# A change to a kernel

A Trainium2 kernel in raw Bass. Each change is traced through the code before it is run; then its result is given, and at the end why.

## The inputs

The reference program's inputs, by name, type and shape:

~~~text
x: float32 [2, 256, 256]
ctx_1024: float32 [2, 4096, 256]
mask_BxS2_bk0: bool [2, 4096]
mask_BxS2_ik0: int32 [2, 4096]
L0_xattn_Wq: float32 [256, 256]
L0_xattn_bq: float32 [256]
L0_xattn_Wk: float32 [256, 256]
L0_xattn_bk: float32 [256]
L0_xattn_Wv: float32 [256, 256]
L0_xattn_bv: float32 [256]
L0_xattn_Wo: float32 [256, 256]
L0_xattn_bo: float32 [256]
L0_attn_scale1: float32 [256]
L0_attn_scale2: float32 [256]
L0_attn_gamma: float32 [256]
L0_attn_qkv_w: float32 [768, 256]
L0_attn_proj_w: float32 [256, 256]
L0_attn_proj_b: float32 [256]
L0_attn_conv1_w: float32 [512, 256]
L0_attn_conv1_b: float32 [512]
L0_attn_conv2_w: float32 [256, 512]
L0_attn_conv2_b: float32 [256]
L0_ffn_w1_w: float32 [1024, 256]
L0_ffn_w1_s: float32 [1024]
L0_ffn_w2_w: float32 [1024, 256]
L0_ffn_w2_s: float32 [1024]
L0_ffn_h1_w: float32 [1024, 1024]
L0_ffn_h1_s: float32 [1024]
L0_ffn_h2_w: float32 [1024, 1024]
L0_ffn_h2_s: float32 [1024]
L0_ffn_w3_w: float32 [256, 1024]
L0_ffn_w3_s: float32 [256]
L1_xattn_Wq: float32 [256, 256]
L1_xattn_bq: float32 [256]
L1_xattn_Wk: float32 [256, 256]
L1_xattn_bk: float32 [256]
L1_xattn_Wv: float32 [256, 256]
L1_xattn_bv: float32 [256]
L1_attn_Wq: float32 [256, 256]
L1_attn_Wk: float32 [256, 256]
L1_attn_Wv: float32 [256, 256]
L1_attn_gamma: float32 [1]
L1_ffn_gate_w: float32 [8, 256]
L1_ffn_w_gate: float32 [8, 128, 256]
L1_ffn_w_up: float32 [8, 128, 256]
L1_ffn_w_down: float32 [8, 256, 128]
L2_xattn_Wq: float32 [256, 256]
L2_xattn_bq: float32 [256]
L2_xattn_Wk: float32 [256, 256]
L2_xattn_bk: float32 [256]
L2_xattn_Wv: float32 [256, 256]
L2_xattn_bv: float32 [256]
L2_attn_W_k: float32 [256, 256]
L2_attn_W_v: float32 [256, 256]
L2_attn_W_o: float32 [256, 256]
L2_ffn_router_w: float32 [256, 8]
L2_ffn_router_b: float32 [8]
L2_ffn_routed_w1: float32 [8, 256, 128]
L2_ffn_routed_w3: float32 [8, 256, 128]
L2_ffn_routed_w2: float32 [8, 128, 256]
L2_ffn_shared_w1: float32 [2, 256, 128]
L2_ffn_shared_w3: float32 [2, 256, 128]
L2_ffn_shared_w2: float32 [2, 128, 256]
L3_xattn_q_w: float32 [256, 256]
L3_xattn_q_b: float32 [256]
L3_xattn_k_w: float32 [256, 256]
L3_xattn_k_b: float32 [256]
L3_xattn_v_w: float32 [256, 256]
L3_xattn_v_b: float32 [256]
L3_attn_Wq: float32 [256, 256]
L3_attn_Wk: float32 [256, 256]
L3_attn_Wv: float32 [512, 256]
L3_attn_Wg: float32 [512, 256]
L3_attn_Wo: float32 [256, 512]
L3_attn_gnorm_w: float32 [128]
L3_ffn_wq: float32 [256, 256]
L3_ffn_bq: float32 [256]
L3_ffn_wk: float32 [256, 256]
L3_ffn_bk: float32 [256]
L3_ffn_wv: float32 [256, 256]
L3_ffn_bv: float32 [256]
L3_ffn_wo: float32 [256, 256]
L3_ffn_bo: float32 [256]
L3_ffn_ln1_g: float32 [256]
L3_ffn_ln1_b: float32 [256]
L3_ffn_ln2_g: float32 [256]
L3_ffn_ln2_b: float32 [256]
L3_ffn_wr: float32 [256, 8]
L3_ffn_w1: float32 [8, 256, 1024]
L3_ffn_b1: float32 [8, 1024]
L3_ffn_w2: float32 [8, 1024, 256]
L3_ffn_b2: float32 [8, 256]
~~~

## The kernel

This version passes the check below. Parts that the changes do not touch are left out, as marked.

~~~python
import itertools
from contextlib import ExitStack
import numpy as np
import concourse.bass as bass
from concourse import mybir
ALU = mybir.AluOpType
ACT = mybir.ActivationFunctionType
F32 = mybir.dt.float32
BF16 = mybir.dt.bfloat16
U8 = mybir.dt.uint8
I32 = mybir.dt.int32
AX = mybir.AxisListType.X
T = 512
# ... lines 14 to 17 left out
PACK = {
    "c": [("ident", 128), ("triu", 128), ("iota8", 32), ("ones", 128)],
    "s0": [("Wq", 512), ("Wk", 512), ("Wv", 512), ("Wo", 512), ("bq", 2), ("bk", 2), ("bv", 2), ("bo", 256)],
    "s1": [("qkv", 1536), ("proj", 512), ("conv1", 1024), ("conv2", 1024), ("s1", 2), ("s2", 2),
           ("gamma", 256), ("pb", 256), ("c1b", 4), ("c2b", 256), ("bd16", 128)],
    "s2": [("w1", 2048), ("w2", 2048), ("w3", 2048), ("w1s", 8), ("w2s", 8), ("h1s", 8), ("h2s", 8), ("w3s", 256)],
    "s2h": [(f"h{i}", 1024) for i in range(16)],
    "s3": [("Wq", 512), ("Wk", 512), ("Wv", 512), ("bq", 2), ("bk", 2), ("bv", 256)],
    "s4": [("Wq", 512), ("Wk", 512), ("Wv", 512), ("gamma", 1)],
    "s5": [("gate", 16), ("esel", 1024)] + [(f"{k}{e}", 256) for e in range(8) for k in ("g", "u", "d")],
    "s6": [("Wq", 512), ("Wk", 512), ("Wv", 512), ("bq", 2), ("bk", 2), ("bv", 256)],
# ... lines 29 to 35 stand in the diff
            ("g1", 2), ("b1n", 2), ("g2", 256), ("b2n", 256), ("wr", 16), ("b1", 64), ("b2", 256), ("dsel", 128),
            ("iota", 128)],
    "s11e": [(f"{k}{e}", 2048) for e in range(8) for k in ("w1_", "w2_")],
}
def places():
    at, where, span = 0, {}, {}
    for stage, entries in PACK.items():
        start = at
        for name, cols in entries:
            where[stage, name] = (at - start, cols)
# ... lines 46 to 48 left out
WHERE, SPAN, TOTAL = places()
class Silent:
    def then_inc(self, *a):
        return self
    def op(self, *a, **k):
        return self
    wait_ge = dma_start = matmul = transpose = activation = copy = mul = op
    tensor_scalar = tensor_tensor = tensor_copy = tensor_reduce = reciprocal = op
    memset = bn_stats = bn_aggr = scalar_tensor_tensor = op
class Program:
    def __init__(self, name, e, semaphore, at):
        self.name, self.e, self.semaphore, self.at = name, e, semaphore, at
        self.count, self.seen, self.latest = {}, {}, None
    def inc(self, what, *point, by=1):
        what = f"{self.name}_{what}"
        self.count[what] = self.count.get(what, 0) + by
        assert self.at.get(point, (what,))[0] == what, point
        self.latest = self.at[point] = (what, self.count[what])
        return self.semaphore(what), by
    def lands(self, what, *point):
        return self.inc(what, *point, by=16)
    def end(self, stage):
        self.at["end", self.name, stage] = self.latest
    def wait_ge(self, *points):
        need = {}
        for p in points:
            if p is None:
                continue
            what, value = self.at.get(p, (None, 0))
            assert what or type(self.e) is Silent, p
            if value > max(self.seen.get(what, 0), need.get(what, 0)):
                need[what] = value
        for what, value in need.items():
            self.seen[what] = value
            self.e.wait_ge(self.semaphore(what), value)
    def wait_last(self):
        what, value = self.latest
# ... lines 86 to 88 left out
class Banks:
    def __init__(self, has):
        self.has, self.busy, self.rings = has, {}, []
    def ring(self, *slots):
        self.rings.append(Ring(self, slots))
        return self.rings[-1]
# ... lines 95 to 98 left out
    def of(self, *use):
        return self.has.get(use, (0, 1))
class Ring:
    def __init__(self, banks, slots):
        self.banks, self.slots, self.i = banks, slots, 0
    def take(self, use, *gone):
        slot = self.slots[self.i % len(self.slots)]
        self.i += 1
        before = [p for b in slot for p in self.banks.busy.get(b, ())]
        for b in slot:
            self.banks.busy[b] = gone
        assert self.banks.has.setdefault(use, slot) == slot, use
        return slot[0], before
def mm(te, o, pairs, first=True, final=True):
    n = len(pairs)
    for k, (l, r) in enumerate(pairs):
        last = te.matmul(o, l, r, start=first and k == 0, stop=final and k == n - 1, skip_group_check=True)
    return last
def mat(a, kt):
    return a.rearrange("p (k o) -> p k o", k=kt)
def tok(i):
    return slice(i * 128, i * 128 + 128)
def up8(a):
    return a.unsqueeze(2).to_broadcast([128, 4, 8])
def perceiver(nc, pack, x_in, ctx_n, ctx_t, mask0, mask1, rows9, out):
    with ExitStack() as ctx:
        def sb(name, shape, dt=F32):
            return ctx.enter_context(nc.sbuf_tensor(name, shape, dt))
        PS = ctx.enter_context(nc.psum_tensor("PS", [128, 8, 512], F32))
        CT = sb("CT", [128, 2, 8192])
        CN = sb("CN", [128, 64, 256])
        X = sb("X", [128, 4, 256])
        H = sb("H", [128, 4, 256])
        HT = sb("HT", [128, 2, 512])
        CST = sb("CST", [128, SPAN["c"][1]])
        SM = sb("SM", [128, 1200])
        AR = sb("AR", [128, 15640])
        CNf = CN[:].rearrange("p a b -> p (a b)")
        CTf = CT[:].rearrange("p a b -> p (a b)")
        Hf = H[:].rearrange("p a b -> p (a b)")
# ... lines 139 to 143 left out
        def view(base, off, *shape):
            n = int(np.prod(shape))
            a = base[:, off:off + n]
            if len(shape) == 2:
                a = a.rearrange("p (a b) -> p a b", b=shape[1])
            if len(shape) == 3:
                a = a.rearrange("p (a b c) -> p a b c", b=shape[1], c=shape[2])
            if len(shape) == 4:
                a = a.rearrange("p (a b c d) -> p a b c d", b=shape[1], c=shape[2], d=shape[3])
            return a
# ... lines 154 to 156 left out
        def sm(*shape):
            n = int(np.prod(shape))
            a = view(SM, sm_at[0], *shape)
            sm_at[0] += n
            assert sm_at[0] < 1150
            return a
        def placed(stage, base, off, first=None, end=None):
# ... lines 164 to 168 left out
            got = {}
# ... lines 170 to 178 left out
        banks = Banks(has)
        PB = banks.ring((0,), (1,), (2,), (3,), (4,), (5,))
        def bank(*use):
            return PS[:, banks.of(*use)[0], :]
# ... lines 183 to 196 left out
        def norm_dve(dv, s, src, dst, mv, rs, *points, name="h"):
            ve = dv.e
            dv.wait_ge(*points)
# ... lines 200 to 206 left out
        def stats_dve(dv, s, src, st, mv, i, name, *points):
            dv.wait_ge(*points)
            dv.e.bn_stats(st[:, i, :], src[:, i, :]).then_inc(*dv.inc("norm", name + "_st", s, i))
            dv.wait_ge((name + "_st", s, i))
            dv.e.bn_aggr(mv[:, i, :], st[:, i, :]).then_inc(*dv.inc("norm", name + "_mv", s, i))
        def norm_act(ac, s, rs, name="h"):
# ... lines 213 to 218 left out
        def rms_act(ac, s, name, src, junk, ss, rs, *points):
            for i in range(4):
                ac.wait_ge(*points[i])
                ac.e.activation(junk[:, i, :], src[:, i, :], ACT.Square, accum_out=ss[:, i:i + 1]).then_inc(
# ... lines 223 to 225 left out
        def rms_dve(dv, s, name, src, dst, ss, rs):
# ... lines 227 to 231 left out
            for i in range(4):
                dv.wait_ge((name + "_rs", s))
                ve.tensor_scalar(dst[:, i, :], src[:, i, :], rs[:, i:i + 1], None, ALU.mult).then_inc(
                    *dv.inc("norm", name, s, i))
        def turn_pe(pe, s, name, src, rows, gone):
            for i in range(4):
                b, before = PB.take((name, s, i), *gone(i))
                pe.wait_ge(*before, (rows, s, i), ("cst",))
                pe.e.transpose(PS[:, b, 0:128], src[:, i, 0:128], ident)
                pe.e.transpose(PS[:, b, 128:256], src[:, i, 128:256], ident).then_inc(
                    *pe.inc("turned", name + "_ps", s, i))
        def turn_out(pr, s, name, dst, which):
            for i in range(which, 4, 2):
                pr.wait_ge((name + "_ps", s, i))
                copy = pr.e.copy if which else pr.e.tensor_copy
                copy(dst[:, :, tok(i)], bank(name, s, i)[:, 0:256].rearrange("p (k t) -> p k t", k=2)).then_inc(
                    *pr.inc("turn", name, s, i))
        def turn_all(pe, s, name, src, rows):
            turn_pe(pe, s, name, src, rows, lambda i: [(name, s, i)])
        def add_row_pool(pl, s, row, *points):
            for i in range(4):
                pl.wait_ge(*points)
                pl.e.tensor_tensor(X[:, i, :], X[:, i, :], row, ALU.add).then_inc(*pl.inc("row", "row", s, i))
        def add_x_dve(dv, s, i, use, *points):
            dv.wait_ge(*points)
            dv.e.tensor_tensor(X[:, i, :], bank(*use)[:, 0:256], X[:, i, :], ALU.add).then_inc(*dv.inc("x", "x", s, i))
# ... lines 258 to 268 stand in the diff
        md9 = nc.dram_tensor("mask_row", (2, KEYS), BF16, kind="Internal").ap()
        KEY_JOBS = [(b, m, c) for b in range(2) for m in range(2) for c in range(8)]
        JOBS = {}
# ... lines 272 to 278 stand in the diff
                upto[kind] += 1
        assert upto == {"k": 32, "v": 32}, upto
        def job_halves(kind, n):
            if kind == "k":
                b2, m, c = KEY_JOBS[n]
                s0 = b2 * KEYS + c * 512
                return [(slice(0, 512), [(Wk9[:, kt, tok(m)], CT[:, kt, s0:s0 + 512])], kt == 0, kt == 1)
# ... lines 286 to 310 stand in the diff
                ac.wait_ge(("job_ps", kind, n), ("stored", kind, n - 2) if n > 1 else ("v_ones",))
                ac.e.copy(v[:, :, :, 0:16], ps.rearrange("p (y h r) -> p y h r", y=2, r=16)).then_inc(
                    *ac.inc("keys", "job", kind, n))
        def jobs_act(ac, jobs):
            for kind, n in jobs:
                job_act(ac, kind, n)
# ... lines 317 to 323 stand in the diff
            pl.wait_last()
            ge.tensor_tensor(r, r, p[:, 0, :], ALU.subtract).then_inc(*pl.inc("split", "rest", 9, n))
            pl.wait_last()
            ge.tensor_copy(p[:, 1, :], r).then_inc(*pl.inc("split", "p1", 9, n))
            pl.wait_last()
            ge.tensor_tensor(p[:, 2, :], r, p[:, 1, :], ALU.subtract).then_inc(*pl.inc("split", "p2", 9, n))
# ... lines 330 to 337 left out
        def jobs_pool(pl, place, *points):
            for kind, n in JOBS[place]:
                if kind == "k":
                    pl.wait_ge(*points)
                job_pool(pl, kind, n)
        def job_sp(sp, kind, n):
            if kind == "k":
                b2, m, c = KEY_JOBS[n]
                sp.wait_ge(("p2", 9, n))
                sp.e.dma_start(kd9[:, b2, m * 128:m * 128 + 128, c * 512:c * 512 + 512].rearrange("s p t -> p s t"),
                               KP9[n % 2]).then_inc(*sp.lands(f"k_out{n % 2}", "stored", kind, n))
            else:
                sp.wait_ge(("job", kind, n))
                sp.e.dma_start(vd9[:, n // 16, n % 16, :], VS9[n % 2]).then_inc(
                    *sp.lands(f"v_out{n % 2}", "stored", kind, n))
        def jobs_sp(sp, *places):
            for place in places:
                for kind, n in JOBS[place]:
                    job_sp(sp, kind, n)
# ... lines 357 to 398 left out
        def xattn(s, W, scale, places, masked):
            sm_begin()
            rs_n, st, mv = sm(4), sm(4, 6), sm(4, 2)
            Wq, Wk, Wv = (mat(W[k], 2) for k in ("Wq", "Wk", "Wv"))
# ... lines 403 to 405 left out
            OT, CX = HT, Hf.rearrange("p (k t) -> p k t", k=2)
# ... lines 407 to 411 left out
            def pe_part(pe):
# ... lines 413 to 451 left out
                src, Wf, ready = OT, Wv, [("ot", s, i) for i in range(4)]
                if project:
# ... lines 454 to 458 left out
                    src, Wf, ready = CX, mat(W["Wo"], 2), [("cx", s, m) for m in range(2)]
# ... lines 460 to 499 left out
                        ve.tensor_reduce(mxc[:, i, c:c + 1], o, AX, ALU.max).then_inc(*dv.inc("score", "mxc", s, i, c))
# ... lines 501 to 683 left out
                ve.tensor_copy(KV1[:, i, 256:512], bank("kv", 1, i)[:, 256:512]).then_inc(*dv.inc("proj", "v", 1, i))
# ... lines 685 to 690 left out
                ve.tensor_copy(c, ps[:, 128:129]).then_inc(*dv.inc("mixed", "ksum", 1, b2, m))
# ... lines 692 to 697 left out
                ve.tensor_scalar(t, ps[:, 256:512], 1e-6, None, ALU.add).then_inc(*dv.inc("mixed", "den", 1, b2, m))
# ... lines 699 to 708 left out
                ve.tensor_tensor(y, y, HB1[:, i, :], ALU.add).then_inc(*dv.inc("proj", "yh", 1, i))
# ... lines 710 to 749 left out
            ge.tensor_tensor(W1["pb"], W1["pb"], W1["gamma"], ALU.mult).then_inc(*pl.inc("row", "pbg", 1))
# ... lines 751 to 753 left out
                ge.tensor_tensor(HB1[:, i, :], H[:, i, :], W1["pb"], ALU.add).then_inc(*pl.inc("row", "hb", 1, i))
# ... lines 755 to 765 left out
        for name, cols in PACK["s2"]:
# ... lines 767 to 979 left out
        def logits_dve(dv, s, lg, row=None):
# ... lines 981 to 1122 left out
        COLS = (0, 1, 2, 0, 1, 0)
# ... lines 1124 to 1139 left out
        def split_done(*key):
            return [("p0", *key), ("p1", *key), ("p2", *key)]
# ... lines 1142 to 1155 left out
        def attention(s, QP, KP, VP, CTX, PT, RC, dsel, scale, ready, AO=None, BD=None, free=None):
            P1, ST = banks.ring((0,), (1,)), banks.ring((2, 3, 4, 5))
            R = len(PT)
# ... lines 1159 to 1188 left out
            def dve_part(dv):
                ve = dv.e
                for what, u in attention_steps():
# ... lines 1192 to 1195 left out
                    if what == "fold":
                        ps, r = bank("fold", s, u), RC[:, u % 2, :]
# ... lines 1198 to 1230 left out
        def values_dve(dv, s, VP, row=None):
# ... lines 1232 to 1235 left out
                    dv.e.tensor_copy(by_head(VP[:, n, :]), p).then_inc(*dv.inc("proj", "v", s, n))
# ... lines 1237 to 1251 left out
        def pe_7(pe):
# ... lines 1253 to 1260 left out
            for g in range(4):
                pe.wait_ge(("sq", 7, g))
                te.matmul(PS[:, banks.of("q", 7, g)[0], :], W7["nsel"], SQ7[:, g, :], start=False, stop=True,
                          skip_group_check=True).then_inc(*pe.inc("proj", "n_ps", 7, g))
# ... lines 1265 to 1296 left out
        def act_7(ac):
# ... lines 1298 to 1303 left out
            for g in range(4):
                ac.wait_ge(("qp", 7, g))
                ac.e.activation(KP7[:, g, :], bank("q", 7, g), ACT.Identity, scale=W7["rows"][:, 2:3],
                                bias=W7["rows"][:, 3:4]).then_inc(*ac.inc("proj", "kp", 7, g))
# ... lines 1308 to 1319 left out
        def sync_7(sp):
            se = sp.e
            after(sp, 7)
            se.dma_start(*w8_load).then_inc(*sp.lands("w8", "w", 8))
# ... lines 1324 to 1338 left out
        def dve_8(dv):
# ... lines 1340 to 1356 left out
            ve.tensor_reduce(den8, R8, AX, ALU.add).then_inc(*dv.inc("route", "den", 8))
# ... lines 1358 to 1363 left out
        def act_8(ac):
# ... lines 1365 to 1368 left out
            ac.e.activation(ex8, ex8, ACT.Exp).then_inc(*ac.inc("route", "ex", 8))
# ... lines 1370 to 1376 left out
        def sync_8(sp):
            after(sp, 8)
            sp.e.dma_start(*w8_late).then_inc(*sp.lands("w8b", "late", 8))
            jobs_sp(sp, "b8")
            for q in range(4):
                sp.wait_ge(*[("stored", "v", n) for n in range(16)])
                sp.e.dma_start(CNf[:, 2304 * q:2304 * q + 2304], vd9[:, 0, 4 * q:4 * q + 4, :]).then_inc(
# ... lines 1384 to 1390 stand in the diff
        o = 12288
        RT9 = [view(AR, o + 512 * k, 512) for k in range(2)]
        CX9 = [view(AR, o + 1024 + 256 * k, 256) for k in range(2)]
# ... lines 1394 to 1456 stand in the diff
                pe.wait_ge(*before, *ht_all(9))
                mm(te, PS[:, b, :], [(Wq9[:, kt, tok(m)], HT[:, kt, :]) for kt in range(2)]).then_inc(
# ... lines 1459 to 1465 stand in the diff
                    turn_rows(n)
# ... lines 1467 to 1499 stand in the diff
            ve = dv.e
            after(dv, 9)
            ve.tensor_copy(IDB9, ident).then_inc(*dv.inc("fill", "idb", 9))
            ve.memset(MM9, 0.0).then_inc(*dv.inc("fill", "mm0", 9))
            dv.wait_ge(("mm0", 9))
# ... lines 1505 to 1516 stand in the diff
                dv.wait_ge(("mm_hi", 9, n))
                ve.tensor_tensor(MM9[:, a, :, 98], mxs9[:, a, :], MM9[:, a, :, 97], ALU.subtract).then_inc(
                    *dv.inc("best", "mm_lo", 9, n))
            def turn_rows(n):
# ... lines 1521 to 1530 stand in the diff
                    best(n, k)
                if what == "best_rows":
                    best_rows(n)
                if what == "turn_rows":
# ... lines 1535 to 1541 stand in the diff
                        x = X[:, 2 * b2 + i, 16 * h:16 * h + 16]
                        dv.wait_ge(("ri", 9, n), ("row", 9, 3))
                        ve.scalar_tensor_tensor(out=x, in0=ps[:, i, 0:16], scalar=ri9[:, n, i:i + 1], in1=x, op0=ALU.mult,
                                                op1=ALU.add).then_inc(*dv.inc("mixed", "fin", 9, n))
                    if h == 15:
                        x_done(dv, 9, 2 * b2, ("fin", 9, n))
                        x_done(dv, 9, 2 * b2 + 1, ("fin", 9, n))
            dv.end(9)
        def act_9(ac):
            ae = ac.e
            begin_act(ac, 9, s9_rs)
            warm(ac, ACT.Exp)
# ... lines 1554 to 1574 stand in the diff
                split_p2_pool(pl, (9, "q", m), QP9[:, 2, m, :], RT9[m], QP9[:, 1, m, :])
            pl.wait_last()
            add_row_pool(pl, 9, W9["bv"], *h_all(9))
            for place in ("b9", "s9", "heads"):
                jobs_pool(pl, place)
            pl.end(9)
        W10, w10_load = placed("s10", CNf, 0)
        def sync_9(sp):
            se = sp.e
            def fetch(n, *points):
                b2, h = HEADS[n]
                k = n % 4
                out = [("stored", "k", 16 * b2 + 8 * (h // 8) + c) for c in range(8)]
                for r, part in enumerate(ROWS):
                    sp.wait_ge(*out, *points)
                    se.dma_start(KSL[k][16 * r:16 * r + 16], kd9[part, b2, 16 * h:16 * h + 16, :]).then_inc(
                        *sp.lands(f"fetch{k}", "fetched", n))
                sp.wait_ge(("mask_out",))
                se.dma_start(KSL[k][96:97], md9[b2:b2 + 1, :]).then_inc(*sp.lands(f"fetch{k}", "fetched", n))
                if n < 4:
# ... lines 1595 to 1623 stand in the diff
        sm_begin()
        s10_rs = sm(4)
        ss10, rr10 = sm(4, 4), sm(4, 4)
        RQ, RK = view(CTf, 0, 2, 512), view(CTf, 1024, 2, 512)
# ... lines 1628 to 1635 left out
        def two(a):
            return a.rearrange("p (b t) -> p b t", b=2)
        def pe_10(pe):
# ... lines 1639 to 1657 left out
            for b2, h in bh:
# ... lines 1659 to 1664 left out
                z.then_inc(*pe.inc("score", "at_ps", 10, b2, h))
            for i in range(4):
# ... lines 1667 to 1672 left out
                z.then_inc(*pe.inc("mixed", "o_ps", 10, i))
# ... lines 1674 to 1686 left out
        def dve_10(dv):
# ... lines 1688 to 1691 left out
            for n, (a, s, dst, sc, m) in enumerate(turned10):
                dv.wait_ge(("ra_ps", n), ("rot", n - 1) if n else None)
                ve.tensor_tensor(two(tA), two(bank("ra", n)), cos, ALU.mult).then_inc(*dv.inc("rotate", "ra", n))
                dv.wait_ge(("rb_ps", n))
                ve.tensor_tensor(two(tB), two(bank("rb", n)), sin, ALU.mult).then_inc(*dv.inc("rotate", "rb", n))
# ... lines 1697 to 1699 left out
                ve.tensor_scalar(dst[:, m, :], tA, sc, None, ALU.mult).then_inc(*dv.inc("rotate", "rot", n))
            for b2, h in bh:
                dv.wait_ge(("at_ps", 10, b2, h))
                ve.tensor_tensor(AT10[:, 4 * b2 + h, :].rearrange("p (j t) -> p j t", j=2),
                                 bank("at", 10, b2, h).rearrange("p (j t) -> p j t", j=2), dec10[:, :, h, :],
                                 ALU.mult).then_inc(*dv.inc("score", "at", 10, b2, h))
# ... lines 1706 to 1731 left out
        def act_10(ac):
            ae = ac.e
# ... lines 1734 to 1910 left out
                ve.tensor_tensor(QP11[:, g, cols], QP11[:, g, cols], bank("best", 11, u)[:, 0:256], ALU.add).then_inc(
                    *dv.inc("best", "mq", 11, u))
# ... lines 1913 to 2012 left out
        def act_11(ac):
            ae = ac.e
# ... lines 2015 to 2029 left out
            for what, e in expert_steps():
# ... lines 2031 to 2035 left out
                if what == "hidden":
                    for m in range(4):
                        ac.wait_ge(("hh_ps", e, 1), ("yy_ps", e - 2) if e > 1 else None)
                        ae.activation(HH11[p][:, 4 + m, :], bank("hh", e, 1)[:, tok(m)], ACT.Relu,
                                      bias=W11["b1"][:, e * 8 + 4 + m:e * 8 + 5 + m]).then_inc(
# ... lines 2041 to 2045 left out
        def pool_11(pl):
            ge = pl.e
# ... lines 2048 to 2055 left out
        def sync_11(sp):
            se = sp.e
# ... lines 2058 to 2117 left out
        def sync_program(sp):
# ... lines 2119 to 2131 left out
            sp.e.dma_start(out.rearrange("b (i p) d -> p (b i) d", p=128), X[:]).then_inc(*sp.lands("out", "out"))
# ... lines 2133 to 2140 left out
        def _(eng):
            sync_program(Program("sp", eng, semaphore, at))
        @block.tensor
        def _(eng):
            tensor_program(Program("pe", eng, semaphore, at))
        @block.vector
        def _(eng):
            vector_program(Program("dve", eng, semaphore, at))
        @block.scalar
        def _(eng):
            scalar_program(Program("act", eng, semaphore, at))
        @block.gpsimd
        def _(eng):
# ... lines 2154 to 2173 left out
def _constants():
# ... lines 2175 to 2180 left out
    c["bd16"] = np.kron(np.eye(8), np.ones((16, 16))).astype(np.float32)
    c["bd32"] = np.kron(np.eye(4), np.ones((32, 32))).astype(np.float32)
    ds = np.zeros((128, 128), np.float32)
    for j in range(4):
        ds[32 * j + 16, 32 * j:32 * j + 32] = 1.0
    c["dsel"] = ds
    p = np.arange(128)
    p = p % 32
    c["nsel"] = np.where((p[:, None] < 16) & ((p[None, :] == 16) | (p[None, :] == 17))
# ... lines 2190 to 2195 stand in the diff
    c["esel"] = esel.reshape(128, 1024)
    inv = (1.0 / np.float32(10000.0) ** (np.arange(0, 64, 2, dtype=np.float32) / np.float32(64))).astype(np.float32)
    ang = (np.arange(256, dtype=np.float32)[None, :] * inv[:, None]).astype(np.float32)
    cos, sin = np.cos(ang).astype(np.float32), np.sin(ang).astype(np.float32)
    c["cos"] = np.concatenate([cos, cos, cos, cos])
    c["sin"] = np.concatenate([-sin, sin, -sin, sin])
    gam = (1.0 - np.exp2(-5.0 - np.arange(4, dtype=np.float32))).astype(np.float32)
# ... lines 2203 to 2206 left out
def _pack(a):
    R = _rows_to_partitions
# ... lines 2209 to 2213 left out
    L = "L0_xattn_"
    put("s0", Wq=R(a[L + "Wq"]), Wk=R(a[L + "Wk"].T), Wv=R(a[L + "Wv"]), Wo=R(a[L + "Wo"]), bq=_col(a[L + "bq"]),
        bk=_col(a[L + "bk"]), bv=_col(a[L + "bv"]), bo=_row(a[L + "bo"]))
    L = "L0_attn_"
    put("s1", qkv=R(a[L + "qkv_w"].T), proj=R(a[L + "proj_w"].T), conv1=R(a[L + "conv1_w"].T),
        conv2=R(a[L + "conv2_w"].T), s1=_col(a[L + "scale1"]), s2=_col(a[L + "scale2"]), gamma=_row(a[L + "gamma"]),
        pb=_row(a[L + "proj_b"]), c1b=_col(a[L + "conv1_b"]), c2b=_row(a[L + "conv2_b"]))
    L = "L0_ffn_"
# ... lines 2222 to 2227 left out
    for st, L in (("s3", "L1_xattn_"), ("s6", "L2_xattn_")):
        put(st, Wq=R(a[L + "Wq"].T), Wk=R(a[L + "Wk"]), Wv=R(a[L + "Wv"].T), bq=_col(a[L + "bq"]),
            bk=_col(a[L + "bk"]), bv=_row(a[L + "bv"]))
    L = "L1_attn_"
    put("s4", Wq=R(a[L + "Wq"].T), Wk=R(a[L + "Wk"].T), Wv=R(a[L + "Wv"].T),
        gamma=np.broadcast_to(a[L + "gamma"].reshape(1, 1), (128, 1)))
    L = "L1_ffn_"
# ... lines 2235 to 2237 left out
    L = "L2_attn_"
    put("s7", Wkp=R(_pad_out(a[L + "W_k"].T)), Wk=R(a[L + "W_k"].T), Wvp=R(_pad_out(a[L + "W_v"].T)),
        Wo=_pad_in(a[L + "W_o"].T))
    L = "L2_ffn_"
# ... lines 2242 to 2245 left out
    L = "L3_xattn_"
    put("s9", Wq=R(a[L + "q_w"].T), Wk=R(a[L + "k_w"].T), Wv=R(a[L + "v_w"].T), bq=_col(a[L + "q_b"]),
        bk=_col(a[L + "k_b"]), bv=_row(a[L + "v_b"]))
    L = "L3_attn_"
    def swap(w):
        return np.ascontiguousarray(w.reshape(4, 2, 32, 256)[:, ::-1]).reshape(256, 256)
    put("s10", Wq=R(a[L + "Wq"].T), Wqs=R(swap(a[L + "Wq"]).T), Wk=R(a[L + "Wk"].T), Wks=R(swap(a[L + "Wk"]).T),
        Wv=R(a[L + "Wv"].T), Wg=R(a[L + "Wg"].T), Wo=R(a[L + "Wo"].T), gn=_row(a[L + "gnorm_w"]))
    L = "L3_ffn_"
    bk = _pad_out(a[L + "bk"].reshape(1, 256)).reshape(16, 32)
    bk[:, 16] = 1.0
    b2 = np.zeros((128, 256), np.float32)
    b2[:8] = a[L + "b2"]
    put("s11", Wq=R(_pad_out(a[L + "wq"])), Wk=R(_pad_out(a[L + "wk"])), Wv=R(a[L + "wv"]), Wo=_pad_in(a[L + "wo"]),
        bq=_col(_pad_out(a[L + "bq"].reshape(1, 256))), bk=_col(bk), bv=_row(a[L + "bv"]), bo=_row(a[L + "bo"]),
# ... lines 2261 to 2265 left out
    for stage, entries in PACK.items():
        for name, cols in entries:
            o, _ = WHERE[stage, name]
# ... lines 2269 to 2298 left out
~~~

## The check

Each version is built for the chip and then run in the instruction-level simulator with its race detector on. The run must end, and the outputs must be finite and agree with the reference within bounds. A version can fail by a data race, a semaphore race, a deadlock, NaN or inf, wrong values, a read of memory that it has not written, or a refusal by the build. The simulator fills memory that was never written with NaN and refuses most reads of bytes that still belong to an earlier tile. The race detector takes semaphore waits and drains, with what follows from them, as order. Queue order serves between TensorE's matmuls and transposes, except in the row-tile case below; on another engine it does not order a compute instruction's write after an earlier compute instruction's read, whatever the distance. It also counts as data races, when nothing orders them, two engines on one PSUM bank and 32-partition quadrant, reads included; two matmuls from different row tiles of one tiling mode into one bank and quadrant; and two Pool instructions in which different Q7 cores both read or both write the same 16 partitions, the cores being counted from each operand's start partition. A wait on an engine's compute instruction covers its earlier compute instructions. Most reads of SBUF or PSUM bytes last written under another tensor's name are refused, padding included.

## Change 1, to the kernel above

~~~diff
--- before.py
+++ after.py
@@ -29,7 +29,8 @@
     "s7": [("Wkp", 1024), ("Wk", 512), ("Wvp", 1024), ("Wo", 1024), ("bd32", 128), ("nsel", 128),
            ("dsel", 128), ("rows", 4)],
     "s8": [("rw", 16), ("rb", 32), ("esel", 1024)] + [(f"{k}{e}", 256) for e in range(10) for k in ("g", "u", "d")],
-    "s9": [("Wq", 512), ("Wk", 512), ("Wv", 512), ("bq", 2), ("bk", 2), ("bv", 256), ("sum17", 17)],
+    "s9": [("Wq", 512), ("Wk", 512), ("Wv", 512), ("bq", 2), ("bk", 2), ("bv", 256), ("sum17", 17),
+           ("select", 288)],
     "s10": [("Wq", 512), ("Wqs", 512), ("Wk", 512), ("Wks", 512), ("Wv", 1024), ("Wg", 1024), ("Wo", 1024),
             ("gn", 128), ("cos", 256), ("sin", 256), ("decay", 2048)],
     "s11": [("Wq", 1024), ("Wk", 1024), ("Wv", 512), ("Wo", 1024), ("bq", 4), ("bk", 4), ("bv", 256), ("bo", 256),
@@ -258,11 +259,11 @@
             x_done(dv, s, i, ("x", s, i))
         W9, w9_load = placed("s9", CNf, 9216)
         o = 9216 + SPAN["s9"][1]
-        KR9 = [view(CNf, o + 512 * k, 512) for k in range(5)]
-        KP9 = [view(CNf, o + 2560 + 768 * k, 768).bitcast(BF16).rearrange("p (s t) -> p s t", s=3) for k in range(2)]
-        VS9f = CNf[:, o + 4096:o + 5248]
+        KR9 = [view(CNf, o + 512 * k, 512) for k in range(4)]
+        KP9 = [view(CNf, o + 2048 + 768 * k, 768).bitcast(BF16).rearrange("p (s t) -> p s t", s=3) for k in range(2)]
+        VS9f = CNf[:, o + 3584:o + 4736]
         VS9 = [VS9f[:, 576 * k:576 * k + 576] for k in range(2)]
-        MI9, MB9 = view(CNf, o + 5248, 64).bitcast(I32), view(CNf, o + 5312, 32).bitcast(BF16)
+        MI9, MB9 = view(CNf, o + 4736, 64).bitcast(I32), view(CNf, o + 4800, 32).bitcast(BF16)
         Wq9, Wk9, Wv9 = mat(W9["Wq"], 2), mat(W9["Wk"], 2), mat(W9["Wv"], 2)
         kd9 = nc.dram_tensor("k_parts", (3, 2, 256, KEYS), BF16, kind="Internal").ap()
         vd9 = nc.dram_tensor("v_ones", (128, 2, 16, 576), F32, kind="Internal").ap()
@@ -272,7 +273,7 @@
         upto = {"k": 0, "v": 0}
         for place, kinds in (("b1", "kvkv"), ("s1a", "v"), ("s1b", "vv"), ("s1c", "v"), ("b2", "kv"), ("b3", "kv"),
                              ("b4", "kv"), ("b5", "kvk"), ("b6", "kvkv"), ("b7", "kvk"), ("s7", "v"), ("b8", "kvkv"),
-                             ("b9", "kkk"), ("s9", "vvvvvkkkvkvkv"), ("heads", "vvvvvvvvkkkkkkkkkkk")):
+                             ("b9", "vv"), ("s9", "kkkvvv"), ("heads", "kv" * 8 + "vvv" + "k" * 8)):
             JOBS[place] = []
             for kind in kinds:
                 JOBS[place].append((kind, upto[kind]))
@@ -286,25 +287,26 @@
                         for kt in range(2)]
             return [(slice(y * 256, y * 256 + 256), [(CT[:, kt, (2 * n + y) * 128:(2 * n + y) * 128 + 128], Wv9[:, kt, :])
                                                      for kt in range(2)], True, True) for y in range(2)]
-        def job_half_pe(pe, kind, n, half, b, *points):
+        def job_half_pe(pe, ring, kind, n, half):
             cols, pairs, first, final = job_halves(kind, n)[half]
-            pe.wait_ge(*points, ("w", 9))
-            z = mm(pe.e, PS[:, b, cols], pairs, first, final)
+            if half == 0:
+                b, before = ring.take(("job", kind, n), ("job", kind, n))
+                pe.wait_ge(*before, ("w", 9))
+            z = mm(pe.e, bank("job", kind, n)[:, cols], pairs, first, final)
             if half:
                 z.then_inc(*pe.inc("keys", "job_ps", kind, n))
         def job_pe(pe, ring, kind, n):
-            b, before = ring.take(("job", kind, n), ("job", kind, n))
-            job_half_pe(pe, kind, n, 0, b, *before)
-            job_half_pe(pe, kind, n, 1, b)
+            for half in range(2):
+                job_half_pe(pe, ring, kind, n, half)
         def jobs_pe(pe, place):
             for kind, n in JOBS[place]:
                 job_pe(pe, PB, kind, n)
-        def job_act(ac, kind, n, ps=None):
-            ps = bank("job", kind, n) if ps is None else ps
+        def job_act(ac, kind, n):
+            ps = bank("job", kind, n)
             if kind == "k":
                 m = KEY_JOBS[n][1]
-                ac.wait_ge(("job_ps", kind, n), ("p2", 9, n - 5) if n > 4 else None)
-                ac.e.activation(KR9[n % 5], ps, ACT.Identity, bias=W9["bk"][:, m:m + 1]).then_inc(
+                ac.wait_ge(("job_ps", kind, n), ("p2", 9, n - 4) if n > 3 else None)
+                ac.e.activation(KR9[n % 4], ps, ACT.Identity, bias=W9["bk"][:, m:m + 1]).then_inc(
                     *ac.inc("keys", "job", kind, n))
             else:
                 v = VS9[n % 2].rearrange("p (y c) -> p y c", y=2)[:, :, 0:272].rearrange("p y (h r) -> p y h r", r=17)
@@ -317,7 +319,7 @@
         def job_pool(pl, kind, n):
             if kind == "v":
                 return
-            ge, r, p = pl.e, KR9[n % 5], KP9[n % 2]
+            ge, r, p = pl.e, KR9[n % 4], KP9[n % 2]
             pl.wait_ge(("job", kind, n), ("stored", kind, n - 2) if n > 1 else None)
             pl.wait_last()
             ge.tensor_copy(p[:, 0, :], r).then_inc(*pl.inc("split", "p0", 9, n))
@@ -1384,7 +1386,7 @@
                     *sp.lands(f"v_in{q}", "v_in", 0, q))
         sm_begin()
         s9_rs = sm(4)
-        MX9, mxs9, ri9 = sm(2, 2, 8), sm(2, 2), sm(32, 2)
+        MX9, mxs9, ri9 = sm(2, 2, 4), sm(2, 2), sm(32, 2)
         QS9 = view(AR, 0, 4096).bitcast(BF16).rearrange("p (h t) -> p h t", h=16)
         KSL = [view(AR, 4096 + 2048 * k, 2048).bitcast(BF16) for k in range(4)]
         QP9 = view(AR, 10240, 1536).bitcast(BF16).rearrange("p (s m t) -> p s m t", s=3, m=2)
@@ -1394,63 +1396,88 @@
         o += 1536
         MM9 = view(AR, o, 256).bitcast(BF16).rearrange("p (a i r) -> p a i r", a=2, i=2)
         IDB9 = view(AR, o + 256, 64).bitcast(BF16)
-        PT9 = [view(a, 0, 4, 256) for a in (Hf, HT[:].rearrange("p a b -> p (a b)"), AR[:, o + 320:o + 1344])]
+        PT9 = [view(a, 0, 4, 256) for a in (Hf, HT[:].rearrange("p a b -> p (a b)"), AR[:, 12288:13312],
+                                            AR[:, o + 320:o + 1344])]
+        SEL9 = W9["select"].bitcast(BF16).rearrange("p (o s r) -> p o s r", o=2, s=3)
         VP9b = [CTf[:, 8192 * (n // 14) + 288 * (n % 14):8192 * (n // 14) + 288 * (n % 14) + 288] for n in range(28)]
         VP9b += [VS9f[:, 288 * n:288 * n + 288] for n in range(4)]
-        qd9 = nc.dram_tensor("q_parts", (3, 256, 512), BF16, kind="Internal").ap()
         HEADS = [(b, h) for b in range(2) for h in range(16)]
-        V_LAST = max(n for n, (kind, j) in enumerate(JOBS["heads"]) if kind == "v")
+        jobs, HEAD_JOBS = list(JOBS["heads"]), []
+        for n in range(20):
+            HEAD_JOBS.append({step: jobs.pop(0) for step in ((2, 6) if n < 7 else (2,))})
+        assert not jobs
+        V_LAST = max(n for n, given in enumerate(HEAD_JOBS) for job in given.values() if job[0] == "v")
         def start_steps():
             jobs = list(JOBS["s9"])
-            for _ in range(6):
+            for _ in range(2):
                 yield ("job", *jobs.pop(0))
-            for u in range(24):
-                yield "best", u // 16, u % 16
-                if u % 3 == 2 and jobs:
+            for u in range(12):
+                if u in (0, 1, 3, 5):
+                    yield "select", (u + 1) // 2, 0
+                if u > 5 and jobs:
                     yield ("job", *jobs.pop(0))
-                if u == 15:
+                yield "best", u // 8, u % 8
+                if u == 7:
                     yield "best_rows", 0, 0
-                if u == 18:
+                if u == 9:
                     yield "turn_rows", 0, 0
             assert not jobs
         def head_steps():
             for n in range(32):
                 for s in range(8):
-                    i, u = 8 * n + s, 16 * n + 2 * s + 24
+                    i = 8 * n + s
                     yield "score", n, s
-                    if u < 512:
-                        yield "best", u // 16, u % 16
+                    job = HEAD_JOBS[n].get(s) if n < len(HEAD_JOBS) else None
+                    if job:
+                        yield ("half", *job)
+                    if i + 12 < 256:
+                        yield "best", (i + 12) // 8, (i + 12) % 8
+                    if job:
+                        yield ("job", *job)
                     if s == 4 and n + 1 < 32:
                         yield "best_rows", n + 1, 0
                     if s == 3 and n:
                         yield "finish", n - 1, 0
                     if s == 5 and n + 1 < 32:
                         yield "turn_rows", n + 1, 0
-                    if s > 5 and n < len(JOBS["heads"]):
-                        yield "job", n, s - 6
-                    if i > 1:
+                    if i % 2 and i > 2:
+                        yield "mix", (i - 3) // 8, (i - 3) % 8
                         yield "mix", (i - 2) // 8, (i - 2) % 8
-                    if u < 512:
-                        yield "best", u // 16, u % 16 + 1
             yield "mix", 31, 6
             yield "mix", 31, 7
             yield "finish", 31, 0
-        P9, PR9, ST9 = banks.ring((0,), (1,)), banks.ring((2,), (3,), (4,), (5,)), banks.ring((2, 3), (4, 5))
+        BP9, SR9 = banks.ring((0, 1), (2, 3)), banks.ring((4,), (5,), (6,))
+        PB4 = banks.ring((2,), (3,), (4,), (5,))
+        def selected(g):
+            return [8 * (g // 2) + 2 * k + g % 2 for k in range(4)]
         def pe_9(pe):
             te = pe.e
             begin_pe(pe, 9)
             def best(n, u):
                 b2, h = HEADS[n]
-                b, before = P9.take(("best", 9, n, u), ("best", 9, n, u))
-                pe.wait_ge(*before, ("fetched", n), ("q_in",))
-                te.matmul(PS[:, b, :], QS9[0:97, h, tok(2 * b2 + u // 8)],
-                          KSL[n % 4][0:97, (u % 8) * 512:(u % 8) * 512 + 512], start=True, stop=True,
-                          skip_group_check=True).then_inc(*pe.inc("best", "best_ps", 9, n, u))
+                b, before = BP9.take(("best", 9, n, u), ("best", 9, n, u))
+                pe.wait_ge(*before, ("fetched", n), ("ones_row",), ("qs", h))
+                for y in range(2):
+                    c = 2 * (u % 4) + y
+                    z = te.matmul(PS[:, b + y, :], QS9[0:97, h, tok(2 * b2 + u // 4)],
+                                  KSL[n % 4][0:97, c * 512:c * 512 + 512], start=True, stop=True, skip_group_check=True)
+                z.then_inc(*pe.inc("best", "best_ps", 9, n, u))
             def turn_rows(n):
-                pb = PS[:, 6 + n % 2, 256:384].bitcast(BF16)
-                pe.wait_ge(("mm_lo", 9, n), ("idb", 9), ("fin", 9, n - 2) if n > 1 else None)
+                b, before = SR9.take(("rows", n), ("mrow", 9, n))
+                pb = PS[:, b, 0:128].bitcast(BF16)
+                pe.wait_ge(*before, ("mm_lo", 9, n), ("idb", 9))
                 te.transpose(pb[:, 0:128], MM9[:, n % 2, 0, :], IDB9)
                 te.transpose(pb[:, 128:256], MM9[:, n % 2, 1, :], IDB9).then_inc(*pe.inc("turned", "row_ps", 9, n))
+            def select(g):
+                m, odd = g // 2, g % 2
+                got = [PB4.take(("sel", h), ("qs", h)) for h in selected(g)]
+                pe.wait_ge(*[p for _, before in got for p in before], *split_done(9, "q", m))
+                for s in range(3):
+                    for k, (b, _) in enumerate(got):
+                        r = slice(32 * k, 32 * k + 32)
+                        z = te.matmul(PS[0:96, b, :], SEL9[r, odd, s, :], QP9[r, s, m, :], start=s == 0, stop=s == 2,
+                                      skip_group_check=True)
+                z.then_inc(*pe.inc("proj", "sel_ps", g))
             turn_all(pe, 9, "ht", H, "h")
             for m in range(2):
                 b, before = PB.take(("q", 9, m), ("r", 9, "q", m))
@@ -1459,7 +1486,9 @@
                     *pe.inc("proj", "q_ps", 9, m))
             for what, n, k in start_steps():
                 if what == "job":
-                    job_pe(pe, PR9, n, k)
+                    job_pe(pe, SR9, n, k)
+                if what == "select":
+                    select(n)
                 if what == "best":
                     best(n, k)
                 if what == "turn_rows":
@@ -1467,33 +1496,36 @@
             for what, n, k in head_steps():
                 if what == "score":
                     b2, h = HEADS[n]
-                    b, before = ST9.take(("st", 9, n, k), ("e", 9, n, k))
-                    pe.wait_ge(*before, ("mrow", 9, n))
-                    for y in range(4):
-                        z = te.matmul(PS[:, b + y // 2, (y % 2) * 256:(y % 2) * 256 + 256],
-                                      KSL[n % 4][0:99, (4 * k + y) * 128:(4 * k + y) * 128 + 128],
-                                      QS9[0:99, h, b2 * 256:b2 * 256 + 256], start=True, stop=True, skip_group_check=True)
-                    z.then_inc(*pe.inc("score", "st_ps", 9, n, k))
+                    for y in range(2):
+                        b, before = SR9.take(("st", 9, n, k, y), ("e", 9, n, k, y))
+                        pe.wait_ge(*before, ("mrow", 9, n))
+                        for z in range(2):
+                            c = 4 * k + 2 * y + z
+                            last = te.matmul(PS[:, b, z * 256:z * 256 + 256], KSL[n % 4][0:99, c * 128:c * 128 + 128],
+                                             QS9[0:99, h, b2 * 256:b2 * 256 + 256], start=True, stop=True,
+                                             skip_group_check=True)
+                        last.then_inc(*pe.inc("score", "st_ps", 9, n, k, y))
                 if what == "best":
                     best(n, k)
-                if what == "job":
-                    job_half_pe(pe, *JOBS["heads"][n], k, 7 - n % 2, ("mrow", 9, n + 1))
+                if what in ("half", "job"):
+                    job_half_pe(pe, SR9, n, k, what == "job")
                 if what == "turn_rows":
                     turn_rows(n)
                 if what == "finish":
-                    pe.wait_ge(("cx", 9, n))
+                    b, before = SR9.take(("fin", n), ("fin", 9, n))
+                    pe.wait_ge(*before, ("cx", 9, n))
                     for i in range(2):
-                        z = te.matmul(PS[:, 6 + n % 2, 384 + 17 * i:401 + 17 * i], CX9[n % 2][:, tok(i)], W9["sum17"],
-                                      start=True, stop=True, skip_group_check=True)
+                        z = te.matmul(PS[:, b, 17 * i:17 * i + 17], CX9[n % 2][:, tok(i)], W9["sum17"], start=True,
+                                      stop=True, skip_group_check=True)
                     z.then_inc(*pe.inc("mixed", "fin_ps", 9, n))
                 if what == "mix":
                     b2, h = HEADS[n]
-                    taken = ("job", *JOBS["heads"][n - 1]) if 0 < n <= len(JOBS["heads"]) else ("mrow", 9, n)
-                    pe.wait_ge(("e", 9, n, k), taken, ("v_in", 0, k // 2) if b2 == 0 else ("v_in", 1))
+                    pe.wait_ge(("e", 9, n, k, 0), ("e", 9, n, k, 1), ("cx", 9, n - 1) if n else None,
+                               ("v_in", 0, k // 2) if b2 == 0 else ("v_in", 1))
                     for y in range(4):
                         v = VP9b[4 * k + y] if b2 else VP9[:, 4 * k + y, :]
-                        z = te.matmul(PS[32 * y:32 * y + 32, 6 + n % 2, 0:256], v[:, 17 * h:17 * h + 32],
-                                      PT9[(8 * n + k) % 3][:, y, :], start=k == 0, stop=k == 7, skip_group_check=True)
+                        z = te.matmul(PS[32 * y:32 * y + 32, 7, 0:256], v[:, 17 * h:17 * h + 32],
+                                      PT9[(8 * n + k) % 4][:, y, :], start=k == 0, stop=k == 7, skip_group_check=True)
                     z.then_inc(*pe.inc("mixed", "mix", 9, n, k))
             pe.end(9)
         def dve_9(dv):
@@ -1505,12 +1537,13 @@
             ve.memset(MM9[:, :, :, 96], 1.0).then_inc(*dv.inc("fill", "mm", 9))
             norm_dve(dv, 9, X, H, xmv, s9_rs, *x_norm(9))
             def best(n, u):
+                b = banks.of("best", 9, n, u)[0]
                 dv.wait_ge(("best_ps", 9, n, u), ("mxs", 9, n - 2) if n > 1 else None)
-                ve.tensor_reduce(MX9[:, n % 2, u // 8, u % 8:u % 8 + 1], bank("best", 9, n, u), AX, ALU.max).then_inc(
-                    *dv.inc("best", "best", 9, n, u))
+                ve.tensor_reduce(MX9[:, n % 2, u // 4, u % 4:u % 4 + 1], PS[:, b:b + 2, :].rearrange("p a b -> p (a b)"), AX,
+                                 ALU.max).then_inc(*dv.inc("best", "best", 9, n, u))
             def best_rows(n):
                 a = n % 2
-                dv.wait_ge(("best", 9, n, 15))
+                dv.wait_ge(("best", 9, n, 7))
                 ve.tensor_reduce(mxs9[:, a, :], MX9[:, a], AX, ALU.max).then_inc(*dv.inc("best", "mxs", 9, n))
                 dv.wait_ge(("mxs", 9, n), ("mm", 9), ("row_ps", 9, n - 2) if n > 1 else None)
                 ve.tensor_copy(MM9[:, a, :, 97], mxs9[:, a, :]).then_inc(*dv.inc("best", "mm_hi", 9, n))
@@ -1521,10 +1554,11 @@
                 b2, h = HEADS[n]
                 dv.wait_ge(("row_ps", 9, n))
                 ve.tensor_copy(QS9[96:99, h, b2 * 256:b2 * 256 + 256],
-                               PS[:, 6 + n % 2, 256:384].bitcast(BF16)[96:99, :]).then_inc(*dv.inc("turn", "mrow", 9, n))
+                               bank("rows", n)[:, 0:128].bitcast(BF16)[96:99, :]).then_inc(*dv.inc("turn", "mrow", 9, n))
             turn_out(dv, 9, "ht", HT, 0)
             for m in range(2):
                 split_r_dve(dv, (9, "q", m), bank("q", 9, m), RT9[m], W9["bq"][:, m:m + 1], 0.25, ("q_ps", 9, m))
+            for m in range(2):
                 split_d_dve(dv, (9, "q", m), QP9[:, 0, m, :], RT9[m])
             for what, n, k in itertools.chain(start_steps(), head_steps()):
                 if what == "best":
@@ -1535,7 +1569,7 @@
                     turn_rows(n)
                 if what == "finish":
                     b2, h = HEADS[n]
-                    ps = PS[:, 6 + n % 2, 384:418].rearrange("p (i r) -> p i r", i=2)
+                    ps = bank("fin", n)[:, 0:34].rearrange("p (i r) -> p i r", i=2)
                     dv.wait_ge(("fin_ps", 9, n))
                     ve.reciprocal(ri9[:, n, :], ps[:, :, 16]).then_inc(*dv.inc("mixed", "ri", 9, n))
                     for i in range(2):
@@ -1554,21 +1588,28 @@
             turn_out(ac, 9, "ht", HT, 1)
             for m in range(2):
                 split_p0_act(ac, (9, "q", m), QP9[:, 0, m, :], RT9[m])
+            for m in range(2):
                 split_p1_act(ac, (9, "q", m), QP9[:, 1, m, :], RT9[m])
             for what, n, k in start_steps():
                 if what == "job":
                     job_act(ac, n, k)
+                if what == "select":
+                    for h in selected(n):
+                        ac.wait_ge(("sel_ps", n))
+                        ae.copy(QS9[0:96, h, :], bank("sel", h)[0:96, :]).then_inc(*ac.inc("proj", "qs", h))
             for what, n, k in head_steps():
                 if what == "score":
-                    b, i = banks.of("st", 9, n, k)[0], 8 * n + k
-                    ac.wait_ge(("st_ps", 9, n, k), ("mix", 9, (i - 3) // 8, (i - 3) % 8) if i > 2 else None)
-                    ae.activation(PT9[i % 3], PS[:, b:b + 2, :].rearrange("p a (c q) -> p (a c) q", c=2),
-                                  ACT.Exp).then_inc(*ac.inc("exp", "e", 9, n, k))
-                if what == "job" and k == 1:
-                    job_act(ac, *JOBS["heads"][n], PS[:, 7 - n % 2, :])
+                    i = 8 * n + k
+                    for y in range(2):
+                        ac.wait_ge(("st_ps", 9, n, k, y), ("mix", 9, (i - 4) // 8, (i - 4) % 8) if i > 3 else None)
+                        ae.activation(PT9[i % 4][:, 2 * y:2 * y + 2, :],
+                                      bank("st", 9, n, k, y).rearrange("p (c q) -> p c q", c=2), ACT.Exp).then_inc(
+                            *ac.inc("exp", "e", 9, n, k, y))
+                if what == "job":
+                    job_act(ac, n, k)
                 if what == "mix" and k == 7:
                     ac.wait_ge(("mix", 9, n, 7), ("fin_ps", 9, n - 2) if n > 1 else None)
-                    ae.copy(CX9[n % 2], PS[:, 6 + n % 2, 0:256]).then_inc(*ac.inc("mixed", "cx", 9, n))
+                    ae.copy(CX9[n % 2], PS[:, 7, 0:256]).then_inc(*ac.inc("mixed", "cx", 9, n))
             end_act(ac, 9)
         def pool_9(pl):
             for m in range(2):
@@ -1595,29 +1636,25 @@
                     se.dma_start(KSL[k][97:99].bitcast(F32), rows9[1:3, 0:2048]).then_inc(
                         *sp.lands(f"fetch{k}", "fetched", n))
             after(sp, 9)
-            se.dma_start(view(AR, 0, 4096)[96:97], rows9[0:1, :]).then_inc(*sp.lands("q_in", "q_in"))
+            se.dma_start(view(AR, 0, 4096)[96:97], rows9[0:1, :]).then_inc(*sp.lands("ones_row", "ones_row"))
             fetch(0)
+            jobs_sp(sp, "b9")
             fetch(1)
-            sp.wait_ge(*split_done(9, "q", 0), *split_done(9, "q", 1))
-            for s in range(3):
-                se.dma_start(qd9[s].rearrange("(m p) t -> p m t", p=128), QP9[:, s]).then_inc(*sp.lands("q_out", "q_out"))
-            for r, s in enumerate(COLS):
-                sp.wait_ge(("q_out",))
-                se.dma_start(QS9[16 * r:16 * r + 16], qd9[s].rearrange("(h d) t -> d h t", d=16)).then_inc(
-                    *sp.lands("q_in", "q_in"))
+            jobs_sp(sp, "s9")
             fetch(2)
-            jobs_sp(sp, "b9", "s9")
             for what, n, k in head_steps():
-                if what == "score" and k == 0 and n + 3 < 32:
-                    fetch(n + 3, ("st_ps", 9, n - 1, 7) if n else None)
-                if what == "job" and k == 1:
-                    job_sp(sp, *JOBS["heads"][n])
-                    if n == V_LAST:
+                if what == "score" and k == 0:
+                    if n + 3 < 32:
+                        fetch(n + 3, ("st_ps", 9, n - 1, 7, 1) if n else ("sel_ps", 3))
+                    if 0 < n <= len(HEAD_JOBS):
+                        for kind, j in HEAD_JOBS[n - 1].values():
+                            job_sp(sp, kind, j)
+                    if n == V_LAST + 1:
                         sp.wait_ge(*[("stored", "v", j) for j in range(16, 32)])
                         for t, count in ((0, 14), (14, 14), (28, 4)):
                             dst = (CTf[:, 0:4032], CTf[:, 8192:12224], VS9f)[t // 14]
-                            se.dma_start(dst, vd9.rearrange("p b j c -> p b (j c)")[:, 1, 288 * t:288 * t + 288 * count]).then_inc(
-                                *sp.lands("v_in1", "v_in", 1))
+                            src = vd9.rearrange("p b j c -> p b (j c)")[:, 1, 288 * t:288 * t + 288 * count]
+                            se.dma_start(dst, src).then_inc(*sp.lands("v_in1", "v_in", 1))
                 if what == "mix" and (n, k) == (15, 7):
                     sp.wait_ge(("mix", 9, 15, 7))
                     se.dma_start(*w10_load).then_inc(*sp.lands("w10", "w", 10))
@@ -2190,6 +2227,12 @@
                          & (np.arange(128)[:, None] // 32 == np.arange(128)[None, :] // 32), -0.5, 0.0).astype(np.float32)
     c["rows"] = np.stack([p != 17, p == 17, p != 16, p == 16], axis=1).astype(np.float32)
     c["sum17"] = (p[:, None] == np.arange(17)[None, :]).astype(np.float32)
+    sel = np.zeros((4, 2, 16, 2, 3, 6, 16), np.uint16)
+    for r, part in enumerate((0, 1, 2, 0, 1, 0)):
+        for odd in range(2):
+            for d in range(16):
+                sel[:, odd, d, odd, part, r, d] = 0x3F80
+    c["select"] = np.ascontiguousarray(sel.reshape(128, 576)).view(np.float32)
     esel = np.zeros((128, 8, 128), np.float32)
     for e in range(8):
         esel[e, e, :] = 1.0
~~~

### Trace

1. Diff inventory.
- PACK "s9" gains `("select", 288)`. In CNf, KR9 drops from 5 slots to 4, and KP9, VS9f, MI9 and MB9 move.
- JOBS gets new strings for "b9", "s9" and "heads".
- `job_half_pe` takes its bank from a ring. `job_act` and `job_pool` use `n % 4`.
- MX9 becomes (2,2,4). PT9 gets four tiles, one over AR 12288:13312. SEL9 is new. The q_parts DRAM trip goes.
- The step generators are rewritten. New rings are BP9 (0,1),(2,3), SR9 4,5,6 and PB4 2..5. Bank 7 holds only the mix.
- PE gets `select`, paired `best`, and one-bank scores. DVE, ACT and SP follow. Semaphore `ones_row` is new.
- The host builds `c["select"]`.

2. Space in CNf. Span s9 was 3*512+2+2+256+17 = 1813 and is now 2101 columns, taking the span as the plain sum, so o = 11317. KR9 is o..o+2048, KP9 ends at o+3584, VS9f at o+4736, MI9 at o+4800, MB9 at o+4832 = 16149, under 16384. AR: MM9 is at 13824, IDB9 at 14080:14144, PT9[3] at 14144:15168, under 15640.

3. Job counts. Before "b9" the strings give 13 k and 16 v. "vv" makes 18 v. "kkkvvv" makes 16 k and 21 v. "heads" adds 8 kv, 3 v and 8 k, giving 32 and 32. It has 27 entries, and HEAD_JOBS takes 7*2+13 = 27, so `assert not jobs` holds. In `start_steps` two jobs go first and u = 6..9 take four, so that list empties too.

4. Select values. SEL9 is 576 bf16 = 2*3*96. Row tile k holds heads 8m+2k and 8m+2k+1, which matches `selected(g)`. For output row 16r+d only part (0,1,2,0,1,0)[r] has 0x3F80, which is bf16 1.0. That is the old COLS order, one nonzero product per row, so the ACT copy to bf16 is exact.

5. Do different row tiles meet in one bank? Each select takes four PB4 banks from a ring of four, so row tile k always writes bank 2+k. A later group waits on the `qs` points. The operands are legal: K = 32 starting at 0/32/64/96, M = 96, output from partition 0, N = 512 in one bank. `start=s == 0` touches only its own bank. One increment on the last matmul covers all four, since the Trainium skill (TensorE page) has MATMULs complete in program order.

6. Banks 2 and 3 are shared by PB4 and BP9. Select(1) at u=1 precedes best(0,1), which waits for its `qs`. Select(2) at u=3 finds `best(0,1)` in busy[2] and busy[3]. Select(3) at u=5 finds best(0,3). `take` gathers `before` over both banks of a BP9 slot. DVE reduces `PS[:, b:b+2, :]`, exactly those two. Four chunk pairs for each of two token tiles fill MX9's 2x4.

7. QS9 rows 0:96 are now written by ACT over old AR bytes. `sel_ps` follows `split_done` (ACT, DVE through p1's input, Pool), so stage 8 readers on those engines are earlier. Row 96 comes from the DMA, and `best` waits `("ones_row",)` and `("qs", h)`. Best covers heads 0 and 1 during start, with selects 0 and 1 issued by u=1. DVE rewrites row 96 only after `row_ps`, behind every best of that head.

8. Is KSL[3] (10240:12288) fetched over live QP9 (10240:11776)? fetch(3) is issued at score(0,0) with `("sel_ps", 3)`. That matmul is the last QP9 reader on PE, and it waited on p0, p1 and p2, whose makers wrote QP9 earlier. PT9[2] lies over RT9; Pool's p2 is its last reader. e(0,2) waits a score issued after select, so that order holds too.

9. Heads pipeline on PT9. At odd i > 2 PE issues mix i-3 and i-2: i=3 gives 0,1; i=5 gives 2,3; i=255 gives 252,253, then the tail 254,255. ACT e(i) waits mix(i-4): e(4) and e(5) need 0 and 1 (issued at 3), e(6) and e(7) need 2 and 3 (issued at 5). PE's first need of e(6) is score 7's ring take or later, so no cycle forms. Chunk 4k+2y+z goes to PT9 row 2y+z, the row that mix reads.

10. SR9 has three banks. After v20 (bank 6) and rows(0) (bank 4), score(0,0) takes 5 and 6, waiting on v19 and v20 at ACT. At n, s=2 the order is two scores, then the half job, and ACT drains in that order. At s=3 `finish` takes a bank freed by DVE `fin`; DVE has best(i+12) before it, as PE does. At s=5 `turn_rows` waits `mm_lo`, produced at s=4 from best(n+1,7), issued at s=3. Between a job's halves only banks 0..3 are written, so the k accumulation keeps its bits.

11. Bank 7: mix(n,0) at s=3 waits `cx(n-1)`, which ACT issues at s=1 after mix(n-1,7). cx(n) waits fin_ps(n-2), already issued. Bank 6's first ring use is at u=6, after waits on DVE best and ACT qs, which cover stage 8 readers of either engine.

12. Job waits against SP. SP stores head n-1's jobs at score(n,0), after fetch(n+3) waits st_ps(n-1,7,1). v23 in head 2 needs stored v21, a head 0 job handled at score(1,0). v22 needs v20, stored among the s9 jobs. k20 in head 4 needs p2 of k16 from head 0. Pool's k18 needs stored k16. v30 in head 10 needs v28 of head 8, stored at score(9,0). In start, v18 needs v16, stored after fetch(0) and before fetch(1). For the earlier places, k n waits p2 of n-4, always in an earlier place: k4 (b4) on k0 (b1), k12 (b8) on k8 (b6).

13. Fetch data. fetch(8) at n=5 needs k8..15, stored by s9. fetch(16) at n=13 needs k16..23, the last in head 7. fetch(24) at n=21 needs k24..31; k31 is head 19's, stored at score(20,0). KSL reuse waits for the last score half.

14. V_LAST = 11 (v31), so SP loads v_in 1 at n=12. k24..31 still read CT then, but at columns 4096 and up of each kt, while the DMA writes 0:4032. Earlier low-column matmuls precede v31's on PE, and v31's store is awaited. VS9f is free after the stored v30 and v31.

15. Removed SP waits on `q_out` and `split_done` guarded only the DRAM trip and, by position, the QP9 overlap now guarded by `sel_ps`. The `after(sp, 9)`, `begin_*` and split helper bodies are left out, as is the issue of `w9_load`, whose range grows by 288 columns inside space that KR9 already used. The interleaved split order keeps r, p0, d, p1, p2 per m.

16. Weighing: no fault is met. The riskiest new accesses are fetch(3) over QP9, closed by `("sel_ps", 3)`, and the three-bank SR9 ring, closed by matching production and drain order. Remaining doubt sits in omitted helpers. The forecast is that the version passes.

Verdict before the run: it passes the check (chance of passing: 84 in 100).

### Result

The version passed the check. It also gave the right result on a Trainium2 chip.

## Why change 1 passed

A near version deadlocked:

~~~text
DeadlockException: Deadlock detected!
simulate(): machine quiescent with 17 timeline(s) still parked — deadlock:
  core 0 I-11908: parked on SemWait { wait: SyncWait { sync_type: semaphore, id: 102, ant_name: Some("pe_score"), wait_mode: sem_ge_imm, wait_value: Some(205), wait_reg: None }, receive_overhead_ns: 4 }
  core 0 I-13485: parked on SemWait { wait: SyncWait { sync_type: semaphore, id: 130, ant_name: Some("act_keys"), wait_mode: sem_ge_imm, wait_value: Some(50), wait_reg: None }, receive_overhead_ns: 8 }
[cut]
~~~

From that version to this one (the hunks that bear on the fault; 2 others are left out):

~~~diff
--- before.py
+++ after.py
@@ -1404,9 +1404,8 @@
         HEADS = [(b, h) for b in range(2) for h in range(16)]
         jobs, HEAD_JOBS = list(JOBS["heads"]), []
-        for n in range(21):
-            at_steps = ((1, 2), (5, 6)) if n < 6 else ((2, 6),)
-            HEAD_JOBS.append([(*jobs.pop(0), *two) for two in at_steps])
+        for n in range(20):
+            HEAD_JOBS.append({step: jobs.pop(0) for step in ((2, 6) if n < 7 else (2,))})
         assert not jobs
-        V_LAST = max(n for n, given in enumerate(HEAD_JOBS) for job in given if job[0] == "v")
+        V_LAST = max(n for n, given in enumerate(HEAD_JOBS) for job in given.values() if job[0] == "v")
         def start_steps():
             jobs = list(JOBS["s9"])
@@ -1429,6 +1428,11 @@
                     i = 8 * n + s
                     yield "score", n, s
+                    job = HEAD_JOBS[n].get(s) if n < len(HEAD_JOBS) else None
+                    if job:
+                        yield ("half", *job)
                     if i + 12 < 256:
                         yield "best", (i + 12) // 8, (i + 12) % 8
+                    if job:
+                        yield ("job", *job)
                     if s == 4 and n + 1 < 32:
                         yield "best_rows", n + 1, 0
@@ -1437,8 +1441,4 @@
                     if s == 5 and n + 1 < 32:
                         yield "turn_rows", n + 1, 0
-                    if n < len(HEAD_JOBS):
-                        for kind, j, *two in HEAD_JOBS[n]:
-                            if s in two:
-                                yield ("half", "job")[two.index(s)], kind, j
                     if i % 2 and i > 2:
                         yield "mix", (i - 3) // 8, (i - 3) % 8
~~~

A job holds a bank of the three-bank `SR9` from its first half until ACT's `("job", kind, n)`. ACT cannot copy before `job_ps`, which only the second half increments (`if half:`). If PE takes three more slots between the halves, it waits on itself. This version yields `("half", *job)`, then `best`, then `("job", *job)` in one step. `best` draws on `BP9`, so nothing takes from `SR9` in between.

The near version gave heads from 6 on `((2, 6),)`: first half at s=2, second at s=6. At s=3 of head 6 the two score halves take the other two banks. `finish` of head 5 then wraps to the job's bank and waits for a copy whose matmul stands later on the same queue.

The count fits. Jobs before the heads number 16 k and 21 v, 37 in all. Heads 0 to 5 add 12, making 49. Head 6's job is the 50th, and the message prints `act_keys` with `wait_value: Some(50)`. The message does not name that waiter's engine: PE's `finish` take waits for this copy, and so does Pool's `job_pool` if the job is a key job. The one on `pe_score` 205 is likely an engine waiting for a later score. Heads 0 to 5 were safe there: with `(1, 2)` and `(5, 6)` only two score takes fall between the halves. The rule comes from `Ring.take` and the in-order PE program; the message confirms a cycle.

The trace in hindsight. The forecast was right, and step 10 came nearest. It noted that between the halves only banks 0 to 3 are written, but used this for the accumulation bits, not for the self-wait.

Step 10 is false in "At s=3 `finish` takes a bank freed by DVE `fin`". The take three places back is the s=2 job in heads 1 to 19, so the wait is on ACT's `("job", ...)`. In heads 20 to 31 it is `("e", 9, n, 2, 1)`. `fin` frees the bank only afterwards.

Steps 7, 11 and 15 lean on left-out helper bodies and earlier stages. The pass settles those doubts for the simulator, and the chip run gave the right result.

To carry over. When an accumulation group is split around other work on a small bank ring, count the ring takes between its halves. If they reach the ring's length, the issuing engine waits for a release that its own later matmul must enable.
